# Start-up: weight scale factors computed in two passes, with the w_qkv load and its pass moved to the front

A Trainium2 kernel in raw Bass, reviewed for correctness before it was run.

## The reference

~~~python
import numpy as np
import jax
import jax.numpy as jnp
def _softmax(x, axis=-1):
    return jax.nn.softmax(x, axis=axis)
def _gelu(x):
    return jax.nn.gelu(x, approximate=True)
def _silu(x):
    return jax.nn.silu(x)
def _sigmoid(x):
    return jax.nn.sigmoid(x)
def _layernorm(x, axis=-1, eps=1e-05):
    m = jnp.mean(x, axis=axis, keepdims=True)
    v = jnp.var(x, axis=axis, keepdims=True)
    return (x - m) / jnp.sqrt(v + eps)
def _scatter_add(tgt, idx, src, axis=0):
    return tgt.at[idx].add(src)
def _segment_sum(src, seg, n):
    return jax.ops.segment_sum(src, seg, n)
kernel_name = 'mk_conv_preact_d2_conv_nhwc512_r2_5e03ec'
def setup_inputs(seed: int=0):
    np.random.seed(seed)
    _w = jnp.asarray
    def _rec_inputs():
        import jax
        import jax.numpy as jnp
        _gk = jax.random.key(seed)
        x = -0.0003929 + 0.9999 * jax.random.normal(jax.random.fold_in(_gk, 1), (8, 32, 32, 256), jnp.float32)
        return x
    x = _rec_inputs()
    def _L0_conv_setup():
        import jax, jax.numpy as jnp
        import numpy as np
        DIM = 256
        NUM_HEADS = 8
        B, NW, W = (8, 32, 32)
        key = jax.random.key(seed)
        k1, k2, k3 = jax.random.split(key, 3)
        x = jax.random.normal(k1, (B, NW, W, DIM), dtype=jnp.float32)
        w_qkv = jax.random.normal(k2, (DIM, 3 * DIM), dtype=jnp.float32) * DIM ** (-0.5)
        w_proj = jax.random.normal(k3, (DIM, DIM), dtype=jnp.float32) * DIM ** (-0.5)
        b_proj = jnp.zeros((DIM,), dtype=jnp.float32)
        return {'x': x, 'w_qkv': w_qkv, 'w_proj': w_proj, 'b_proj': b_proj}
    _L0_conv_all = _L0_conv_setup()
    _L0_conv_in = {k: v for k, v in _L0_conv_all.items() if k in ('w_qkv', 'w_proj', 'b_proj')}
    del _L0_conv_all
    def _L1_conv_setup():
        import jax, jax.numpy as jnp
        import numpy as np
        key = jax.random.key(seed)
        k1, k2, k3, k4, k5 = jax.random.split(key, 5)
        B, H, W, C = (4, 32, 32, 256)
        ratio = 8
        d = C // ratio
        x = jax.random.normal(k1, (B, H, W, C), dtype=jnp.float32)
        Wq = jax.random.normal(k2, (C, d), dtype=jnp.float32) * np.sqrt(2.0 / C)
        Wk = jax.random.normal(k3, (C, d), dtype=jnp.float32) * np.sqrt(2.0 / C)
        Wv = jax.random.normal(k4, (C, C), dtype=jnp.float32) * np.sqrt(2.0 / C)
        gamma = jax.random.normal(k5, (1,), dtype=jnp.float32)
        return {'x': x, 'Wq': Wq, 'Wk': Wk, 'Wv': Wv, 'gamma': gamma}
    _L1_conv_all = _L1_conv_setup()
    _L1_conv_in = {k: v for k, v in _L1_conv_all.items() if k in ('Wq', 'Wk', 'Wv', 'gamma')}
    del _L1_conv_all
    return {'x': x, 'L0_conv_w_qkv': _L0_conv_in['w_qkv'], 'L0_conv_w_proj': _L0_conv_in['w_proj'], 'L0_conv_b_proj': _L0_conv_in['b_proj'], 'L1_conv_Wq': _L1_conv_in['Wq'], 'L1_conv_Wk': _L1_conv_in['Wk'], 'L1_conv_Wv': _L1_conv_in['Wv'], 'L1_conv_gamma': _L1_conv_in['gamma']}
def reference(x, L0_conv_w_qkv, L0_conv_w_proj, L0_conv_b_proj, L1_conv_Wq, L1_conv_Wk, L1_conv_Wv, L1_conv_gamma):
    import jax
    import jax.numpy as jnp
    def _L0_conv_ref(x, w_qkv, w_proj, b_proj):
        import jax, jax.numpy as jnp
        import numpy as np
        DIM = 256
        NUM_HEADS = 8
        B, NW, W = (8, 32, 32)
        batch, nw, w, dim = x.shape
        heads = NUM_HEADS
        dh = dim // heads
        scale = dh ** (-0.5)
        qkv = jnp.einsum('bnwc,cd->bnwd', x, w_qkv)
        qkv = qkv.reshape(batch, nw, w, 3, heads, dh)
        qkv = jnp.transpose(qkv, (3, 0, 4, 1, 2, 5))
        q, k, v = (qkv[0], qkv[1], qkv[2])
        attn = jnp.einsum('bhnqd,bhnkd->bhnqk', q, k) * scale
        attn = jax.nn.softmax(attn, axis=-1)
        out = jnp.einsum('bhnqk,bhnkd->bhnqd', attn, v)
        out = out.reshape(batch, nw, w, dim)
        return jnp.einsum('bnwc,cd->bnwd', out, w_proj) + b_proj
    def _L1_conv_ref(x, Wq, Wk, Wv, gamma):
        import jax, jax.numpy as jnp
        import numpy as np
        B, H, W, C = x.shape
        N = H * W
        q = jnp.einsum('bhwc,cd->bhwd', x, Wq).reshape(B, N, -1)
        k = jnp.einsum('bhwc,cd->bhwd', x, Wk).reshape(B, N, -1)
        v = jnp.einsum('bhwc,cd->bhwd', x, Wv).reshape(B, N, C)
        energy = jnp.einsum('bid,bjd->bij', k, q)
        attn = jax.nn.softmax(energy, axis=-1)
        out = jnp.einsum('bij,bjc->bic', attn, v)
        out = out.reshape(B, H, W, C)
        return gamma * out
    def _gn(v, G=32, eps=1e-05):
        B_, H_, W_, C_ = v.shape
        g = v.reshape(B_, H_, W_, G, C_ // G)
        m = jnp.mean(g, axis=(1, 2, 4), keepdims=True)
        s = jnp.var(g, axis=(1, 2, 4), keepdims=True)
        return ((g - m) / jnp.sqrt(s + eps)).reshape(v.shape)
    def _ln_c(v, eps=1e-06):
        m = jnp.mean(v, axis=-1, keepdims=True)
        s = jnp.var(v, axis=-1, keepdims=True)
        return (v - m) / jnp.sqrt(s + eps)
    def _ln_t(v, eps=1e-05):
        m = jnp.mean(v, axis=-1, keepdims=True)
        s = jnp.var(v, axis=-1, keepdims=True)
        return (v - m) / jnp.sqrt(s + eps)
    def _to_tokens(v):
        B_, H_, W_, C_ = v.shape
        return v.reshape(B_, H_ * W_, C_)
    def _from_tokens(t, like):
        return t.reshape(like.shape)
    x = x + _L0_conv_ref(_gn(x), L0_conv_w_qkv, L0_conv_w_proj, L0_conv_b_proj)
    x = x + _L1_conv_ref(_gn(x), L1_conv_Wq, L1_conv_Wk, L1_conv_Wv, L1_conv_gamma)
    return x
_drawn_inputs = setup_inputs
def setup_inputs(seed=0):
    import zlib
    import numpy as np
    out = dict(_drawn_inputs(seed))
    spreads = {'L0_conv_b_proj': (0.0, 0.1)}
    factors = {}
    for name, (base, spread) in spreads.items():
        noise = np.random.default_rng([zlib.crc32(name.encode()), seed]).standard_normal(out[name].shape)
        drawn = base * np.exp(spread * noise) if base else spread * noise
        out[name] = jnp.asarray(drawn.astype(out[name].dtype))
    for name, factor in factors.items():
        out[name] = (out[name] * factor).astype(out[name].dtype)
    return out
~~~

## The kernel before

This version passed the check below.

Parts that the change does not touch are left out, as marked.

~~~python
import concourse.bass as bass
from concourse import mybir
from contextlib import ExitStack
F32 = mybir.dt.float32
F16 = mybir.dt.float16
ALU = mybir.AluOpType
ACT = mybir.ActivationFunctionType
X = mybir.AxisListType.X
P = 128
IMAGES, TOKENS, CH = 8, 1024, 256
TILES = TOKENS // P
CT = CH // P
CHUNK = 512
CHUNKS = TOKENS // CHUNK
TPC = CHUNK // P
HEADS, DH = 8, 32
WIN = 32
GROUP = 8
DVE_HIGH = (1, 3, 4)
VCOL = CH + 2
EPS = 1e-5
ROW_SCALE = 2.0 ** 15
def nth(b, per, n):
    return b * per + n
def build(nc, x, w_qkv, w_proj, b_proj, wq1, wk1, wv1, gamma, ident_d, group_d, masks_d, out):
    x_v = x.rearrange("b (t y) w c -> b t (y w) c", t=TILES)
    out_v = out.rearrange("b (t y) w c -> b t (y w) c", t=TILES)
    with ExitStack() as ctx:
        def sb(name, shape, dt=F32):
            return ctx.enter_context(nc.sbuf_tensor(name, shape, dt))
        def sem(name):
            return ctx.enter_context(nc.semaphore(name))
# ... lines 33 to 95 left out
        pa = ctx.enter_context(nc.psum_tensor("pa", [P, 4, CHUNK], F32))
        pb = ctx.enter_context(nc.psum_tensor("pb", [P, 4, CHUNK], F32))
# ... lines 98 to 228 left out
        def value_bank(b, j):
            return pb[:, 2 + j % 2, :]
        def qk_bank(b, c):
            return pb[:, 2 + c, :] if last_image(b) else pb[:, c, :]
        def energy_T_banks(b, jt):
            return pb[:, 2:4, :] if last_image(b) and jt % 2 == 1 else pb[:, 0:2, :]
        def split3(out_ap, lhs, rhs, start=True, stop=True):
            (lh, ll), (rh, rl) = lhs, rhs
            nc.tensor.matmul(out_ap, lh, rh, start=start, stop=False)
            nc.tensor.matmul(out_ap, lh, rl, start=False, stop=False)
            return nc.tensor.matmul(out_ap, ll, rh, start=False, stop=stop)
        def last_image(b):
            return isinstance(b, int) and b == IMAGES - 1
        def next_to_last(b):
            return isinstance(b, int) and b == IMAGES - 2
        def result_bank(b, it):
            if last_image(b):
                return pa[:, it, :] if it < 4 else pb[:, it - 4, :]
            if next_to_last(b) and not 4 <= it < 6:
                return pa[:, it if it < 4 else it - 4, :]
            return pb[:, 2 + it % 2, :]
        def out_banks(g):
            return pa[:, 2 * g:2 * g + 2, :].rearrange("p a (n i us) -> p (a n) us i", i=4, us=8)
# ... lines 252 to 258 left out
        def k_spread(eng, b, c):
# ... lines 260 to 262 left out
            eng.nop(nofuse=True)
            cols = slice(c * CHUNK, (c + 1) * CHUNK)
            for r in range(4):
                rows = slice(32 * r, 32 * r + 32)
                eng.dma_start(diag[rows, :, r, cols], qkT[rows, 2:4, cols]).then_inc(a_kd[c], 16)
        def p_spread(eng, b, c, ws=range(4)):
            eng.wait_ge(a_pt, nth(b, 2, c + 1))
# ... lines 270 to 272 left out
            for w in ws:
                rows = slice(32 * w, 32 * w + 32)
                eng.dma_start(diag[rows, c, w, :], pT[rows, c, :]).then_inc(a_pd[c], 16)
        def a_regroup_part(eng, landed, u, ns):
            eng.wait_ge(a_ol, nth(0, 2, 2))
            eng.nop(nofuse=True)
            for n in ns:
                r, s = 2 * u + n // 4, n % 4
                eng.dma_start(o_dst[32 * s:32 * s + 32, r], o_src[32 * r:32 * r + 32, :, s]).then_inc(landed[u], 16)
        def a_regroup(eng, landed, b, rs):
            eng.wait_ge(a_ol, nth(b, 2, 2))
            eng.nop(nofuse=True)
            after(eng, a_y, nth(b, 4, 0))
            eng.nop(nofuse=True)
            for r in rs:
                for s in range(4):
                    eng.dma_start(o_dst[32 * s:32 * s + 32, r], o_src[32 * r:32 * r + 32, :, s]).then_inc(landed, 16)
        def b_stacks(eng, landed, b, ns=range(4)):
            eng.wait_ge(b_qkl, nth(b, 2, 2))
            eng.nop(nofuse=True)
            after(eng, b_st, nth(b, 8, 0))
            eng.nop(nofuse=True)
            for n in ns:
                to, frm = ((q_stack[0:64, :], qk_hl[0:64, :]), (k_stack[32:96, :], qk_hl[64:128, :]),
                           (q_stack[64:96, :], qk_hl[0:32, :]), (k_stack[0:32, :], qk_hl[64:96, :]))[n]
                eng.dma_start(to, frm).then_inc(landed, 16)
        block = ctx.enter_context(nc.Block())
        @block.sync
        def _(sp):
            sp.dma_start(ident[:], ident_d).then_inc(s_turn, 16)
            def load(b):
                for c in range(CHUNKS):
                    after(sp, n_["a"]["tr"], nth(b, 4, 0))
                    sp.nop(nofuse=True)
                    after(sp, a_xb, nth(b, 1, 0))
                    sp.nop(nofuse=True)
                    src = x_v[b] if isinstance(b, int) else x_v[bass.ds(b, 1)].rearrange("o t p c -> (o t) p c")
                    sp.dma_start(xin[:, c * TPC:(c + 1) * TPC, :],
                                 src[c * TPC:(c + 1) * TPC].rearrange("t p c -> p t c")).then_inc(a_load[c], 16)
            def first(i, b, o, m, f):
                if m: p_spread(sp, i + 1, 0)
                if o: store_pair(sp, i - 1, 0)
                if m: p_spread(sp, i + 1, 1)
                for j in (1, 2):
                    if o: store_pair(sp, i - 1, j)
            def second(i, b, o, m, f):
                more = f and not (isinstance(i, int) and i + 3 >= IMAGES)
                if m: a_regroup(sp, a_ox, i + 1, (0, 1) if last_image(i + 1) else range(4))
                if more and not m: load(i + 3)
                if f: k_spread(sp, i + 2, 0)
                if f: k_spread(sp, i + 2, 1)
                if more and m: load(i + 3)
                if m: b_stacks(sp, b_stack, i + 1, (0, 2) if last_image(i + 1) else range(4))
            sp.dma_start(xin[:, 0:TPC, :], x_v[0, 0:TPC].rearrange("t p c -> p t c")).then_inc(a_load[0], 16)
            for n, w in enumerate((wq1, wq1, wk1, wk1)):
                sp.dma_start(wqk1_f[:, :, n * 32:(n + 1) * 32], w.rearrange("(a p) n -> p a n", p=P)).then_inc(s_wqk1, 16)
            sp.dma_start(wp_f, w_proj.rearrange("(a p) n -> p a n", p=P)).then_inc(s_wp, 16)
            load(1)
            sp.wait_ge(s_pool, 2)
            sp.nop(nofuse=True)
            k_spread(sp, 0, 0)
            k_spread(sp, 0, 1)
            p_spread(sp, 0, 0, (0, 1))
            p_spread(sp, 0, 1, (0, 1))
            k_spread(sp, 1, 0)
            for u in range(2):
                a_regroup_part(sp, a_fx, u, (0, 3, 6))
            k_spread(sp, 1, 1)
            load(2)
            b_stacks(sp, b_stack, 0, (0, 2))
            p_spread(sp, 1, 0)
            p_spread(sp, 1, 1)
            all_steps(sp, first, second)
            for j in range(4):
                sp.wait_ge(b_out[j], nth(IMAGES, 16, 0))
        @block.tensor
        def _(pe):
            def transposes(k, b, jobs):
                u = bufs[k]
                for j in jobs:
                    c, ct = divmod(j, CT)
                    if k == "a":
                        pe.wait_ge(a_load[c], nth(b, 16, 16))
                        if image(b, 1):
                            pe.wait_ge(s_unit, 1)
                        else:
                            after(pe, a_sub, nth(b, 2, 0))
                    else:
                        pe.wait_ge(a_x1, nth(b, 4, 2 * (c + 1)))
                        if j < 2:
                            after(pe, b_vl, nth(b, 4, j - 1))
                        else:
                            pe.wait_ge(u["s_xt"], nth(b, 4, j - 1))
                    for t in range(TPC):
                        last = nc.tensor.transpose(turn_bank(k, b, j)[:, t * P:(t + 1) * P],
                                                   u["src"][:, c * TPC + t, ct * P:(ct + 1) * P], ident[:])
                    last.then_inc(u["s_tr"], 1)
            def group_mean(k, b):
                u = bufs[k]
                pe.wait_ge(u["s_mv"], nth(b, 2, 2))
                nc.tensor.matmul(group_bank(k, b, 0), group_avg[:], u["mv"][:, :, 0], start=True, stop=True).then_inc(u["s_gm"], 1)
            def group_var(k, b):
                u = bufs[k]
                pe.wait_ge(u["s_var"], nth(b, 1, 1))
                nc.tensor.matmul(group_bank(k, b, 1), group_avg[:], u["e"][:], start=True, stop=True).then_inc(u["s_gv"], 1)
            def project_T(out_ap, wh, wl, cols, c, nh, nl):
                tok = slice(c * CHUNK, (c + 1) * CHUNK)
                for ct in range(CT):
                    last = split3(out_ap, (wh[:, ct, cols], wl[:, ct, cols]), (nh[:, ct, tok], nl[:, ct, tok]),
                                  start=(ct == 0), stop=(ct == CT - 1))
                return last
            def project(out_ap, lhs, wh, wl, cols):
                for ct in range(CT):
                    last = split3(out_ap, (lhs[0][:, ct], lhs[1][:, ct]), (wh[:, ct, cols], wl[:, ct, cols]),
                                  start=(ct == 0), stop=(ct == CT - 1))
                return last
            def a_project_qk(b, c, ds):
                for d in ds:
# ... lines 391 to 399 left out
                    else:
                        pe.wait_ge(a_x1, nth(b, 4, d - 3))
                    project_T(pa[:, d, :], wqkv_h, wqkv_l, slice(d * P, (d + 1) * P), c, a_nh, a_nl).then_inc(a_qk, 1)
            def a_project_v(b, js):
                for j in js:
# ... lines 405 to 412 left out
                    for t in range(2):
                        tok = slice((2 * j + t) * P, (2 * j + t + 1) * P)
                        last = project(pb[:, j % 2, t * CH:(t + 1) * CH], (a_nh[:, :, tok], a_nl[:, :, tok]),
                                       wqkv_h, wqkv_l, slice(2 * CH, 3 * CH))
                    last.then_inc(a_v, 1)
            def a_scores(b, cs=range(CHUNKS)):
# ... lines 419 to 426 left out
                for t in range(cs[0] * TPC, (cs[-1] + 1) * TPC):
                    for g in range(2):
                        for w in range(4):
                            n = t * 4 + w
                            tok = slice(n * WIN, (n + 1) * WIN)
                            col = (2 * (t % 2) + g) * P
                            last = nc.tensor.matmul(pa[32 * w:32 * w + 32, t // 2, col:col + P].rearrange("p (r k) -> p r k", r=4),
# ... lines 434 to 482 left out
            def b_project_qk(b, b_next, c):
# ... lines 484 to 488 left out
                else:
                    after(pe, b_exp, nth(b, 8, 0))
                project_T(qk_bank(b, c), wqk1_h, wqk1_l, slice(0, P), c, b_nh, b_nl).then_inc(b_qk, 1)
            def b_project_v(b, js):
                for j in js:
# ... lines 494 to 609 left out
            def next_to_last_second(i):
# ... lines 611 to 626 left out
                outputs_behind(i, (0, 1, 2), range(4))
                group_mean("b", i + 1)
                outputs_behind(i, (3,), (0, 1))
                group_var("b", i + 1)
# ... lines 631 to 646 left out
            def second(i, b, o, m, f):
# ... lines 648 to 655 left out
                if b: b_energy_T(i, 1)
                if f: a_project_qk(i + 2, 0, (1,))
                if b and not f: b_project_v(i, (3,))
                if b: b_energy_T(i, 2)
                if f: a_project_qk(i + 2, 0, (2, 3))
                if b: b_energy_T(i, 3)
                if f: a_project_qk(i + 2, 1, (0,))
                if b: b_energy_T(i, 4)
                if b and f and not image(i, 0): b_project_v(i, (3,))
                if f: a_project_qk(i + 2, 1, (1,))
                if b: b_energy_T(i, 5)
                if m: a_projection(i + 1, f, (0, 1))
                if b: b_energy_T(i, 6)
                if m: a_projection(i + 1, f, (2,))
                if m: transposes("b", i + 1, (0, 1))
                if m: a_projection(i + 1, f, (3,))
                if b: b_energy_T(i, 7)
                if f: a_project_qk(i + 2, 1, (2,))
                if f: a_project_qk(i + 2, 1, (3,))
                if m: transposes("b", i + 1, (2, 3))
                for j in range(4):
                    if m and j == 2: group_var("b", i + 1)
                    if f: a_project_v(i + 2, (j,))
                    if m and j == 0: group_mean("b", i + 1)
                if f: a_scores(i + 2)
                for c in range(CHUNKS):
                    if m: b_project_qk(i + 1, f, c)
            pe.wait_ge(s_turn, 16)
            transposes("a", 0, range(4))
            pe.wait_ge(s_group, 16)
            group_mean("a", 0)
            group_var("a", 0)
            pe.wait_ge(s_wmax, 1)
            nc.tensor.transpose(pb[0:5, 0, 0:P], wmax[:], ident[:]).then_inc(s_wmaxT, 1)
            pe.wait_ge(s_diag, 1)
            nc.tensor.matmul(pb[:, 1, 0:5], ones5[:], wmax_diag[:], start=True, stop=True).then_inc(s_unit_ps, 1)
            transposes("a", 1, range(4))
            pe.wait_ge(s_ready, 1)
            a_project_qk(0, 0, range(4))
            a_project_qk(0, 1, (0, 1))
            group_mean("a", 1)
            a_project_qk(0, 1, (2, 3))
            a_project_v(0, (0,))
            group_var("a", 1)
            a_project_v(0, (1, 2, 3))
            a_scores(0)
            a_project_qk(1, 0, range(4))
            a_project_v(1, (0,))
            a_project_qk(1, 1, range(4))
            a_project_v(1, (1,))
            a_output(0, True, 0)
            a_output(0, True, 1)
            a_project_v(1, (2, 3))
            a_scores(1, (0,))
            pe.wait_ge(s_ready, 5)
            a_projection(0, True, range(4))
            transposes("b", 0, (0, 1))
            a_scores(1, (1,))
            transposes("b", 0, (2, 3))
            group_mean("b", 0)
            group_var("b", 0)
            pe.wait_ge(s_pool, 6)
            pe.wait_ge(s_ident, 1)
            for c in range(CHUNKS):
                b_project_qk(0, True, c)
# ... lines 721 to 723 left out
            b_project_v(0, (2,))
            group_mean("a", 2)
            b_project_v(0, (3,))
            b_energy(0, 1, True)
# ... lines 728 to 736 left out
        def _(act):
            def copy_T(k, b, jobs):
                u = bufs[k]
                for j in jobs:
# ... lines 741 to 744 left out
                    nc.scalar.activation(u["xT"][:, ct, c * CHUNK:(c + 1) * CHUNK], turn_bank(k, b, j), ACT.Copy).then_inc(u["s_xt"], 1)
            def normalise(k, b, chunks=range(CHUNKS)):
                u = bufs[k]
                act.wait_ge(u["s_nb"], nth(b, 1, 1))
# ... lines 749 to 758 left out
            def a_copy_q(b, c):
                for d in range(2):
                    act.wait_ge(a_qk, nth(b, 8, 4 * c + d + 1))
                    after(act, a_s, nth(b, 2, 0))
                    nc.scalar.activation(qkT[:, d, c * CHUNK:(c + 1) * CHUNK], pa[:, d, :], ACT.Copy, scale=f_q[:, 0:1]).then_inc(a_qe, 1)
            def a_copy_v(b, js):
                for j in js:
                    act.wait_ge(a_v, nth(b, 4, j + 1))
                    after(act, a_o, nth(b, 1, 0))
                    nc.scalar.activation(v_tok[:, 2 * j:2 * j + 2, :].rearrange("p t n -> p (t n)"), pb[:, j % 2, :], ACT.Copy).then_inc(a_ve, 1)
            def a_exponential(b, c):
                act.wait_ge(a_sub, nth(b, 2, c + 1))
# ... lines 771 to 786 left out
            def b_rows_in(b):
                act.wait_ge(b_row, nth(b, 1, 1))
                nc.scalar.activation(k_stack[96:98, :], pb[96:98, 0:2, :].rearrange("p a n -> p (a n)"), ACT.Copy).then_inc(b_rows, 1)
            def b_exponential(b, jt):
                act.wait_ge(b_st, nth(b, 8, jt + 1))
                after(act, b_el, nth(b, 8, jt - 1))
                src = energy_T_banks(b, jt).rearrange("p a n -> p (a n)")
                if jt not in DVE_HIGH:
                    nc.scalar.activation(e_h[:, jt, :], src, ACT.Exp, scale=f_energy[:, 0:1])
                nc.scalar.activation(e32[:, jt % 2, :], src, ACT.Exp, scale=f_energy[:, 0:1]).then_inc(b_exp, 1)
            def b_scaled(b, it):
                if last_image(b) and it == 7: return
# ... lines 799 to 804 left out
            def first(i, b, o, m, f):
                if m: a_exponential(i + 1, 1)
                if o: b_scaled(i - 1, 0)
                if f: copy_T("a", i + 2, range(4))
                for it in range(1, 5):
                    if o: b_scaled(i - 1, it)
                if f: normalise("a", i + 2, (0,))
                if o: b_scaled(i - 1, 5)
                if f: normalise("a", i + 2, (1,))
                if o: b_scaled(i - 1, 6)
                if m: a_out_high(i + 1)
                if o: b_scaled(i - 1, 7)
                if last_image(i): b_v_high(i, range(3))
            def second(i, b, o, m, f):
# ... lines 819 to 828 left out
                if f: a_copy_q(i + 2, 0)
                if b: b_exponential(i, 3)
                if b: b_exponential(i, 4)
                if b and f and not image(i, 0): b_v_high(i, (3,))
                if f: a_copy_q(i + 2, 1)
                if next_to_last(i):
                    copy_T("b", i + 1, range(4))
                    b_exponential(i, 5)
                    normalise("b", i + 1)
                    b_exponential(i, 6)
                    b_qk_high(i + 1)
                    b_exponential(i, 7)
                    return
                if b: b_exponential(i, 5)
                if b: b_exponential(i, 6)
                if m: copy_T("b", i + 1, (0, 1))
                if b: b_exponential(i, 7)
                if m: copy_T("b", i + 1, (2, 3))
                if f: a_copy_v(i + 2, (0, 1, 2))
                if m: normalise("b", i + 1, (0,))
                if f: a_copy_v(i + 2, (3,))
                if m: normalise("b", i + 1, (1,))
                if m: b_qk_high(i + 1)
                if f: a_exponential(i + 2, 0)
            act.dma_start(xin[:, TPC:, :], x_v[0, TPC:].rearrange("t p c -> p t c")).then_inc(a_load[1], 16)
            act.dma_start(group_avg[:], group_d).then_inc(s_group, 16)
            act.dma_start(bias[:], b_proj.rearrange("(o n) -> o n", o=1).broadcast_to([P, CH])).then_inc(s_bias, 16)
            act.dma_start(wqkv_f, w_qkv.rearrange("(a p) n -> p a n", p=P)).then_inc(s_wqkv, 16)
            act.dma_start(masks[:], masks_d).then_inc(s_const, 16)
            act.dma_start(gam[:], gamma.rearrange("(o n) -> o n", o=1).broadcast_to([P, 1])).then_inc(s_const, 16)
            act.dma_start(wv1_f, wv1.rearrange("(a p) n -> p a n", p=P)).then_inc(s_wv1, 16)
            def weights_high(ns):
                for n in ns:
                    w, h, l, u = scaled[n]
                    nc.scalar.activation(h, w, ACT.Copy, scale=unit_inv[:, u:u + 1]).then_inc(s_high, 1)
            copy_T("a", 0, range(4))
            normalise("a", 0, (0,))
            act.wait_ge(s_unit, 1)
            weights_high((0,))
            normalise("a", 0, (1,))
            a_copy_q(0, 0)
            copy_T("a", 1, range(4))
            a_copy_q(0, 1)
            a_copy_v(0, (0, 1))
            weights_high(range(1, 5))
            a_copy_v(0, (2, 3))
            normalise("a", 1, (0,))
            a_exponential(0, 0)
            normalise("a", 1, (1,))
            a_exponential(0, 1)
            a_copy_q(1, 0)
            p_spread(act, 0, 0, (2, 3))
            p_spread(act, 0, 1, (2, 3))
            a_copy_q(1, 1)
            a_out_high(0)
            a_copy_v(1, (0, 1))
            for u in range(2):
                a_regroup_part(act, a_fx, u, (1, 4, 7))
            a_copy_v(1, (2, 3))
            copy_T("b", 0, range(4))
            a_exponential(1, 0)
            normalise("b", 0)
            a_exponential(1, 1)
            b_qk_high(0)
            copy_T("a", 2, (0, 1, 2))
            b_stacks(act, b_stack, 0, (1, 3))
            copy_T("a", 2, (3,))
            b_v_high(0, range(4))
            normalise("a", 2)
            a_out_high(1)
            all_steps(act, first, second)
        @block.vector
        def _(dve):
            def stats(k, b, chunks=range(CHUNKS)):
                u = bufs[k]
                for c in chunks:
# ... lines 905 to 911 left out
                for ct in range(CT):
                    nc.vector.bn_aggr(u["mv"][:, ct, :], u["st"][:, ct].rearrange("p c s -> p (c s)")).then_inc(u["s_mv"], 1)
            def group_mean(k, b):
                u = bufs[k]
                dve.wait_ge(u["s_gm"], nth(b, 1, 1))
                nc.vector.tensor_scalar(u["gm"][:], group_bank(k, b, 0), -1.0, None, ALU.mult).then_inc(u["s_gmc"], 1)
                dve.wait_ge(u["s_gmc"], nth(b, 1, 1))
                nc.vector.tensor_tensor(u["d"][:], u["mv"][:, :, 0], u["gm"][:], ALU.add).then_inc(u["s_dev"], 1)
                dve.wait_ge(u["s_dev"], nth(b, 1, 1))
                nc.vector.tensor_tensor(u["e"][:], u["d"][:], u["d"][:], ALU.mult).then_inc(u["s_sq"], 1)
                dve.wait_ge(u["s_sq"], nth(b, 1, 1))
                nc.vector.tensor_tensor(u["e"][:], u["e"][:], u["mv"][:, :, 1], ALU.add).then_inc(u["s_var"], 1)
            def group_scale(k, b):
                u = bufs[k]
                dve.wait_ge(u["s_gv"], nth(b, 1, 1))
                nc.vector.tensor_scalar(u["ve"][:], group_bank(k, b, 1), EPS, None, ALU.add).then_inc(u["s_ve"], 1)
            def b_norm_split(b):
                for c in range(CHUNKS):
                    for ct in range(CT):
                        j = c * CT + ct
                        cols = slice(c * CHUNK, (c + 1) * CHUNK)
                        dve.wait_ge(n_["b"]["xn"], nth(b, 4, j + 1))
                        after(dve, b_v, nth(b, 4, 0))
                        nc.vector.tensor_copy(b_nh[:, ct, cols], b_xT[:, ct, cols]).then_inc(n_["b"]["nh"], 1)
                        dve.wait_ge(n_["b"]["nh"], nth(b, 4, j + 1))
                        nc.vector.tensor_tensor(b_nl[:, ct, cols], b_xT[:, ct, cols], b_nh[:, ct, cols], ALU.subtract).then_inc(n_["b"]["nl"], 1)
            def a_copy_k(b, c):
                for d in range(2, 4):
# ... lines 940 to 942 left out
            def a_row_max(b, c):
                dve.wait_ge(a_s, nth(b, 2, c + 1))
                s = pa[:, 2 * c:2 * c + 2, :].rearrange("p a (n k) -> p (a n) k", k=WIN)
                nc.vector.tensor_reduce(a_rmax[:, c, :], s, X, ALU.max).then_inc(a_max, 1)
            def a_subtract(b, c):
                s = pa[:, 2 * c:2 * c + 2, :].rearrange("p a (n k) -> p (a n) k", k=WIN)
# ... lines 949 to 956 left out
            def a_row_sum(b, c):
                dve.wait_ge(a_exp, nth(b, 2, c + 1))
                nc.vector.tensor_reduce(a_rsum[:, c, :], s32[:, c, :].rearrange("p (n k) -> p n k", k=WIN), X, ALU.add).then_inc(a_sum, 1)
                dve.wait_ge(a_sum, nth(b, 2, c + 1))
                nc.vector.reciprocal(a_rinv[:, c, :], a_rsum[:, c, :]).then_inc(a_inv, 1)
            def a_transpose(b, c):
                dve.wait_ge(a_prob, nth(b, 2, c + 1))
# ... lines 964 to 968 left out
            def a_residual(b, js):
                dve.wait_ge(a_xb, nth(b, 1, 1))
                after(dve, n_["b"]["tr"], nth(b, 4, 0))
                for j in js:
                    after(dve, b_copy, nth(b, 4, j - 3))
                    dve.wait_ge(a_y, nth(b, 4, j + 1))
                    nc.vector.scalar_tensor_tensor(x1[:, 2 * j:2 * j + 2, :].rearrange("p t n -> p (t n)"), proj_bank(b, j), f_proj[:, 0:1],
                                                   xb[:, 2 * j:2 * j + 2, :].rearrange("p t n -> p (t n)"), ALU.mult, ALU.add).then_inc(a_x1, 1)
            def b_qk_low(b, cs=range(CHUNKS)):
                after(dve, b_stack, nth(b, 64, 0))
                for c in cs:
                    dve.wait_ge(b_qkh, nth(b, 2, c + 1))
                    cols = slice(c * CHUNK, (c + 1) * CHUNK)
                    nc.vector.scalar_tensor_tensor(qk_hl[:, cols], qk_h[:, cols], masks[:, 0:1], qk_bank(b, c),
                                                   ALU.mult, ALU.add).then_inc(b_qkl, 1)
            def b_v_low(b, js):
                for j in js:
# ... lines 986 to 988 left out
            def b_maximum(b, it):
                dve.wait_ge(b_s, nth(b, 8, it + 1))
                nc.vector.tensor_reduce(max_neg[:, it:it + 1], energy_banks(b, it).rearrange("p a n -> p (a n)"),
                                        X, ALU.max, negate=True).then_inc(b_max, 1)
            def b_max_split(b):
                dve.wait_ge(b_max, nth(b, 8, 8))
                nc.vector.tensor_scalar(max_hl[:, :, 0], max_neg[:], 1.0 / ROW_SCALE, None, ALU.mult).then_inc(b_mxh, 1)
                dve.wait_ge(b_mxh, nth(b, 1, 1))
                nc.vector.scalar_tensor_tensor(max_hl[:, :, 1], max_neg[:], 1.0 / ROW_SCALE, max_hl[:, :, 0],
                                               ALU.mult, ALU.subtract).then_inc(b_mxl, 1)
            def b_exp_low(b, jt):
                dve.wait_ge(b_exp, nth(b, 8, jt + 1))
# ... lines 1001 to 1004 left out
            def b_factor(b, it):
                dve.wait_ge(b_pv, nth(b, 8, it + 1))
                nc.vector.reciprocal(y_inv[:, it:it + 1], result_bank(b, it)[:, CH:CH + 1]).then_inc(b_yinv, 1)
                dve.wait_ge(b_yinv, nth(b, 8, it + 1))
                nc.vector.tensor_tensor(y_fac[:, it:it + 1], y_inv[:, it:it + 1], f_out[:, 0:1], ALU.mult).then_inc(b_yfac, 1)
            def b_finish(b, it):
                dve.wait_ge(b_yfac, nth(b, 8, it + 1))
                dve.wait_ge(b_copy, nth(b, 4, it // 2 + 1))
                dve.wait_ge(b_y, nth(b, 8, it))
                nc.vector.scalar_tensor_tensor(y[:, it, :], result_bank(b, it)[:, 0:CH], y_fac[:, it:it + 1], y[:, it, :],
                                               ALU.mult, ALU.add).then_inc(b_y, 1)
            def last_first(i):
                b_maximum(i, 0)
# ... lines 1018 to 1034 left out
            def first(i, b, o, m, f):
# ... lines 1036 to 1053 left out
                if b: b_maximum(i, 4)
                if f: group_scale("a", i + 2)
                if b: b_maximum(i, 5)
                if o: b_factor(i - 1, 5)
# ... lines 1058 to 1063 left out
            def next_to_last_second(i):
# ... lines 1065 to 1074 left out
                a_residual(i + 1, (2, 3))
                stats("b", i + 1)
                group_mean("b", i + 1)
                group_scale("b", i + 1)
                b_exp_low(i, 4)
                b_norm_split(i + 1)
# ... lines 1081 to 1084 left out
            def second(i, b, o, m, f):
# ... lines 1086 to 1098 left out
                if b: b_exp_low(i, 4)
                if b and f and not image(i, 0): b_v_low(i, (3,))
                if m: a_residual(i + 1, (0,))
                if b: b_exp_low(i, 5)
                if m: a_residual(i + 1, (1, 2))
                if b: b_exp_low(i, 6)
                if m: a_residual(i + 1, (3,))
                if m: stats("b", i + 1, (0,))
                if f: a_copy_k(i + 2, 1)
                if m: stats("b", i + 1, (1,))
                if m: group_mean("b", i + 1)
                if b: b_exp_low(i, 7)
                if m: group_scale("b", i + 1)
                if m: b_norm_split(i + 1)
                if f: a_maximum(i + 2, 0)
                if m: b_qk_low(i + 1)
            chain = [0]
            def link(ins):
                chain[0] += 1
                ins.then_inc(s_chain, 1)
                dve.wait_ge(s_chain, chain[0])
            def weight_maximum(ns):
                for n, w, landed, count in ((0, wqkv_f, s_wqkv, 16), (1, wp_f, s_wp, 16), (2, wqk1_f[:, :, 0:32], s_wqk1, 64),
                                            (3, wqk1_f[:, :, 64:96], s_wqk1, 64), (4, wv1_f, s_wv1, 16))[ns]:
                    dve.wait_ge(landed, count)
                    last = nc.vector.tensor_reduce(wmax[:, n:n + 1], w, mybir.AxisListType.XY, ALU.max, apply_absolute_value=True)
                return last
            stats("a", 0)
            group_mean("a", 0)
            weight_maximum(slice(0, 1))
            group_scale("a", 0)
            weight_maximum(slice(1, 5)).then_inc(s_wmax, 1)
            dve.wait_ge(s_turn, 16)
            nc.vector.tensor_copy(ident_h[:], ident[:]).then_inc(s_ident, 1)
            dve.wait_ge(s_const, 32)
            dve.wait_ge(s_wmaxT, 1)
            link(nc.vector.tensor_reduce(wmax_all[:], pb[0:5, 0, 0:P], X, ALU.max))
            link(nc.vector.tensor_scalar(wmax_all[:], wmax_all[:], 1e-30, 2.0, ALU.max, ALU.mult))
            link(nc.vector.memset(ones5[:], 1.0))
            nc.vector.tensor_scalar(wmax_diag[:], ident[0:5, 0:5], wmax_all[:, 0:1], None, ALU.mult).then_inc(s_diag, 1)
            dve.wait_ge(s_unit_ps, 1)
            link(nc.vector.tensor_copy(unit[:], pb[:, 1, 0:5]))
            nc.vector.reciprocal(unit_inv[:], unit[:]).then_inc(s_unit, 1)
            link(nc.vector.scalar_tensor_tensor(f_q[:], unit[:, 0:1], DH ** -0.5, unit[:, 0:1], ALU.mult, ALU.mult))
            link(nc.vector.tensor_tensor(f_proj[:], unit[:, 0:1], unit[:, 1:2], ALU.mult))
            link(nc.vector.tensor_tensor(f_energy[:], unit[:, 2:3], unit[:, 3:4], ALU.mult))
            link(nc.vector.tensor_tensor(f_out[:], unit[:, 4:5], gam[:], ALU.mult))
            def weights_low(ns):
                for n in ns:
                    w, h, l, u = scaled[n]
                    dve.wait_ge(s_high, n + 1)
                    nc.vector.scalar_tensor_tensor(l, w, unit_inv[:, u:u + 1], h, ALU.mult, ALU.subtract).then_inc(s_ready, 1)
            weights_low((0,))
            a_copy_k(0, 0)
            stats("a", 1)
            group_mean("a", 1)
            a_copy_k(0, 1)
            group_scale("a", 1)
            weights_low(range(1, 5))
            a_maximum(0, 0)
            a_maximum(0, 1)
            a_row_sum(0, 0)
            a_row_sum(0, 1)
            a_copy_k(1, 0)
            a_transpose(0, 0)
            a_transpose(0, 1)
            a_copy_k(1, 1)
            a_out_low(0, 0)
            a_out_low(0, 1)
            a_row_max(1, 0)
            a_residual(0, range(4))
            a_subtract(1, 0)
            stats("b", 0)
            group_mean("b", 0)
            group_scale("b", 0)
            a_row_sum(1, 0)
            b_norm_split(0)
            a_maximum(1, 1)
            b_qk_low(0, (0,))
            a_transpose(1, 0)
            b_qk_low(0, (1,))
            a_row_sum(1, 1)
            b_v_low(0, (0,))
            stats("a", 2, (0,))
            b_v_low(0, (1,))
            b_maximum(0, 0)
            stats("a", 2, (1,))
            group_mean("a", 2)
            b_v_low(0, (2,))
            group_scale("a", 2)
            b_v_low(0, (3,))
            b_maximum(0, 1)
# ... lines 1191 to 1196 left out
        def _(pool):
            def rstd(k, b):
# ... lines 1199 to 1201 left out
                pool.wait_ge(u["s_r"], nth(b, 1, 1))
                nc.gpsimd.tensor_tensor(u["nb"][:], u["gm"][:], u["r"][:], ALU.mult).then_inc(u["s_nb"], 1)
            def a_norm_low(b, chunks):
                for c in chunks:
                    for ct in range(CT):
                        j = c * CT + ct
                        cols = slice(c * CHUNK, (c + 1) * CHUNK)
                        pool.wait_ge(n_["a"]["nh"], nth(b, 4, j + 1))
                        pool.nop(nofuse=True)
                        pool.wait_ge(n_["a"]["xn"], nth(b, 4, j + 1))
                        pool.nop(nofuse=True)
                        nc.gpsimd.tensor_tensor(a_nl[:, ct, cols], a_xT[:, ct, cols], a_nh[:, ct, cols], ALU.subtract).then_inc(n_["a"]["nl"], 1)
            def add_bias(b):
                for c in range(CHUNKS):
# ... lines 1216 to 1218 left out
            def a_probabilities(b, c):
                pool.wait_ge(a_inv, nth(b, 2, c + 1))
                v = s32[:, c, :].rearrange("p (n k) -> p n k", k=WIN)
                nc.gpsimd.tensor_tensor(v, v, a_rinv[:, c, :].unsqueeze(2).broadcast_to([P, 32, WIN]), ALU.mult).then_inc(a_prob, 1)
            def b_keep(b, j):
                pool.wait_ge(a_x1, nth(b, 4, j + 1))
# ... lines 1225 to 1285 left out
_INS = ["x", "L0_conv_w_qkv", "L0_conv_w_proj", "L0_conv_b_proj", "L1_conv_Wq", "L1_conv_Wk", "L1_conv_Wv", "L1_conv_gamma"]
def kernel(**inputs):
# ... lines 1288 to 1300 left out
    args = [nc.dram_tensor(name, a.shape, _mybir.dt.from_np(a.dtype), kind="ExternalInput").ap() for name, a in arrays.items()]
    out = nc.dram_tensor("out_0", (IMAGES, 32, 32, CH), _mybir.dt.float32, kind="ExternalOutput").ap()
# ... lines 1303 to 1306 left out
~~~

## The change

Before the change, the scales of all five weights were found in one pass, after the statistics of image 0 and after every weight had landed. The change loads `w_qkv` first on the sync queue and derives its scale alone, so ScalarE can split that weight before it starts on image 0. A second pass handles the other four weights after image 0's group statistics. Each pass has its own pair of PSUM banks in `pb`, and `s_wmax`, `s_wmaxT`, `s_diag`, `s_unit_ps` and `s_unit` now count to two.

~~~diff
--- before.py
+++ after.py
@@ -298,8 +298,9 @@
                 eng.dma_start(to, frm).then_inc(landed, 16)
         block = ctx.enter_context(nc.Block())
         @block.sync
         def _(sp):
+            sp.dma_start(wqkv_f, w_qkv.rearrange("(a p) n -> p a n", p=P)).then_inc(s_wqkv, 16)
             sp.dma_start(ident[:], ident_d).then_inc(s_turn, 16)
             def load(b):
                 for c in range(CHUNKS):
                     after(sp, n_["a"]["tr"], nth(b, 4, 0))
@@ -353,9 +354,9 @@
                     c, ct = divmod(j, CT)
                     if k == "a":
                         pe.wait_ge(a_load[c], nth(b, 16, 16))
                         if image(b, 1):
-                            pe.wait_ge(s_unit, 1)
+                            pe.wait_ge(s_unit, 2)
                         else:
                             after(pe, a_sub, nth(b, 2, 0))
                     else:
                         pe.wait_ge(a_x1, nth(b, 4, 2 * (c + 1)))
@@ -679,17 +680,21 @@
                     if m and j == 0: group_mean("b", i + 1)
                 if f: a_scores(i + 2)
                 for c in range(CHUNKS):
                     if m: b_project_qk(i + 1, f, c)
+            def weight_unit(k, ns):
+                n = len(ns)
+                pe.wait_ge(s_wmax, k + 1)
+                nc.tensor.transpose(pb[0:n, 2 * k, 0:P], wmax[:, ns[0]:ns[-1] + 1], ident[:]).then_inc(s_wmaxT, 1)
+                pe.wait_ge(s_diag, k + 1)
+                nc.tensor.matmul(pb[:, 2 * k + 1, 0:n], ones5[0:n, :], wmax_diag[0:n, 0:n], start=True, stop=True).then_inc(s_unit_ps, 1)
             pe.wait_ge(s_turn, 16)
+            weight_unit(0, (0,))
             transposes("a", 0, range(4))
             pe.wait_ge(s_group, 16)
             group_mean("a", 0)
             group_var("a", 0)
-            pe.wait_ge(s_wmax, 1)
-            nc.tensor.transpose(pb[0:5, 0, 0:P], wmax[:], ident[:]).then_inc(s_wmaxT, 1)
-            pe.wait_ge(s_diag, 1)
-            nc.tensor.matmul(pb[:, 1, 0:5], ones5[:], wmax_diag[:], start=True, stop=True).then_inc(s_unit_ps, 1)
+            weight_unit(1, (1, 2, 3, 4))
             transposes("a", 1, range(4))
             pe.wait_ge(s_ready, 1)
             a_project_qk(0, 0, range(4))
             a_project_qk(0, 1, (0, 1))
@@ -852,25 +857,24 @@
                 if f: a_exponential(i + 2, 0)
             act.dma_start(xin[:, TPC:, :], x_v[0, TPC:].rearrange("t p c -> p t c")).then_inc(a_load[1], 16)
             act.dma_start(group_avg[:], group_d).then_inc(s_group, 16)
             act.dma_start(bias[:], b_proj.rearrange("(o n) -> o n", o=1).broadcast_to([P, CH])).then_inc(s_bias, 16)
-            act.dma_start(wqkv_f, w_qkv.rearrange("(a p) n -> p a n", p=P)).then_inc(s_wqkv, 16)
             act.dma_start(masks[:], masks_d).then_inc(s_const, 16)
             act.dma_start(gam[:], gamma.rearrange("(o n) -> o n", o=1).broadcast_to([P, 1])).then_inc(s_const, 16)
             act.dma_start(wv1_f, wv1.rearrange("(a p) n -> p a n", p=P)).then_inc(s_wv1, 16)
             def weights_high(ns):
                 for n in ns:
                     w, h, l, u = scaled[n]
                     nc.scalar.activation(h, w, ACT.Copy, scale=unit_inv[:, u:u + 1]).then_inc(s_high, 1)
-            copy_T("a", 0, range(4))
-            normalise("a", 0, (0,))
             act.wait_ge(s_unit, 1)
             weights_high((0,))
-            normalise("a", 0, (1,))
+            copy_T("a", 0, range(4))
+            normalise("a", 0)
             a_copy_q(0, 0)
             copy_T("a", 1, range(4))
             a_copy_q(0, 1)
             a_copy_v(0, (0, 1))
+            act.wait_ge(s_unit, 2)
             weights_high(range(1, 5))
             a_copy_v(0, (2, 3))
             normalise("a", 1, (0,))
             a_exponential(0, 0)
@@ -1122,34 +1126,39 @@
                                             (3, wqk1_f[:, :, 64:96], s_wqk1, 64), (4, wv1_f, s_wv1, 16))[ns]:
                     dve.wait_ge(landed, count)
                     last = nc.vector.tensor_reduce(wmax[:, n:n + 1], w, mybir.AxisListType.XY, ALU.max, apply_absolute_value=True)
                 return last
-            stats("a", 0)
-            group_mean("a", 0)
-            weight_maximum(slice(0, 1))
-            group_scale("a", 0)
-            weight_maximum(slice(1, 5)).then_inc(s_wmax, 1)
-            dve.wait_ge(s_turn, 16)
-            nc.vector.tensor_copy(ident_h[:], ident[:]).then_inc(s_ident, 1)
-            dve.wait_ge(s_const, 32)
-            dve.wait_ge(s_wmaxT, 1)
-            link(nc.vector.tensor_reduce(wmax_all[:], pb[0:5, 0, 0:P], X, ALU.max))
-            link(nc.vector.tensor_scalar(wmax_all[:], wmax_all[:], 1e-30, 2.0, ALU.max, ALU.mult))
-            link(nc.vector.memset(ones5[:], 1.0))
-            nc.vector.tensor_scalar(wmax_diag[:], ident[0:5, 0:5], wmax_all[:, 0:1], None, ALU.mult).then_inc(s_diag, 1)
-            dve.wait_ge(s_unit_ps, 1)
-            link(nc.vector.tensor_copy(unit[:], pb[:, 1, 0:5]))
-            nc.vector.reciprocal(unit_inv[:], unit[:]).then_inc(s_unit, 1)
-            link(nc.vector.scalar_tensor_tensor(f_q[:], unit[:, 0:1], DH ** -0.5, unit[:, 0:1], ALU.mult, ALU.mult))
-            link(nc.vector.tensor_tensor(f_proj[:], unit[:, 0:1], unit[:, 1:2], ALU.mult))
-            link(nc.vector.tensor_tensor(f_energy[:], unit[:, 2:3], unit[:, 3:4], ALU.mult))
-            link(nc.vector.tensor_tensor(f_out[:], unit[:, 4:5], gam[:], ALU.mult))
             def weights_low(ns):
                 for n in ns:
                     w, h, l, u = scaled[n]
                     dve.wait_ge(s_high, n + 1)
                     nc.vector.scalar_tensor_tensor(l, w, unit_inv[:, u:u + 1], h, ALU.mult, ALU.subtract).then_inc(s_ready, 1)
+            def weight_unit(k, ns):
+                n, cols = len(ns), slice(ns[0], ns[-1] + 1)
+                dve.wait_ge(s_wmaxT, k + 1)
+                link(nc.vector.tensor_reduce(wmax_all[0:n, :], pb[0:n, 2 * k, 0:P], X, ALU.max))
+                link(nc.vector.tensor_scalar(wmax_all[0:n, :], wmax_all[0:n, :], 1e-30, 2.0, ALU.max, ALU.mult))
+                nc.vector.tensor_scalar(wmax_diag[0:n, 0:n], ident[0:n, 0:n], wmax_all[0:n, 0:1], None, ALU.mult).then_inc(s_diag, 1)
+                dve.wait_ge(s_unit_ps, k + 1)
+                link(nc.vector.tensor_copy(unit[:, cols], pb[:, 2 * k + 1, 0:n]))
+                nc.vector.reciprocal(unit_inv[:, cols], unit[:, cols]).then_inc(s_unit, 1)
+            link(nc.vector.memset(ones5[:], 1.0))
+            weight_maximum(slice(0, 1)).then_inc(s_wmax, 1)
+            dve.wait_ge(s_turn, 16)
+            nc.vector.tensor_copy(ident_h[:], ident[:]).then_inc(s_ident, 1)
+            weight_unit(0, (0,))
+            stats("a", 0)
+            group_mean("a", 0)
+            weight_maximum(slice(1, 3))
+            group_scale("a", 0)
+            weight_maximum(slice(3, 5)).then_inc(s_wmax, 1)
+            dve.wait_ge(s_const, 32)
+            link(nc.vector.scalar_tensor_tensor(f_q[:], unit[:, 0:1], DH ** -0.5, unit[:, 0:1], ALU.mult, ALU.mult))
             weights_low((0,))
+            weight_unit(1, (1, 2, 3, 4))
+            link(nc.vector.tensor_tensor(f_proj[:], unit[:, 0:1], unit[:, 1:2], ALU.mult))
+            link(nc.vector.tensor_tensor(f_energy[:], unit[:, 2:3], unit[:, 3:4], ALU.mult))
+            link(nc.vector.tensor_tensor(f_out[:], unit[:, 4:5], gam[:], ALU.mult))
             a_copy_k(0, 0)
             stats("a", 1)
             group_mean("a", 1)
             a_copy_k(0, 1)
~~~

## The check

The check is the build for the chip, then a run in the instruction-level simulator with its race detector on. The run must end, and the outputs must be finite and agree with the reference within bounds. The ways it can end:

A. it passes
B. a data race: two accesses to the same memory (SBUF, PSUM or DRAM) that nothing orders, a PSUM bank conflict among them
C. a semaphore race: a wait that different increments can meet, or an increment or clear that is not ordered with a wait and can change what the wait sees
D. deadlock or hang: instructions wait on each other for ever, whether the build finds the cycle, the simulator stops, or the run times out
E. NaN or inf turns up in an output or on the way
F. wrong values: finite, but they differ from the reference by more than the check allows
G. a read of memory that was never written or still holds another tile's data, or an access out of bounds
H. the build refuses the kernel: no space, an operand or instruction that the hardware rules do not allow, or a check of the builder such as low-precision accumulation
I. the chip stops the program with an error

## The review, before the run

**PSUM banks.** This is the riskiest area. Pass k writes `pb[0:n, 2 * k, 0:P]` and `pb[:, 2 * k + 1, 0:n]`, so pass 0 uses banks 0 and 1 and pass 1 uses banks 2 and 3.

- Pass 0: after its matmul into bank 1, TensorE runs straight into `transposes("a", 0, range(4))` while VectorE still copies bank 1 into `unit`. This is safe only if image 0's `turn_bank` is not bank 1 of `pb`. Its definition is not shown. The wait for image 0 is the same `after(pe, a_sub, ...)` branch as for images 2 and up. `a_sub` frees the score banks, which are in `pa`. Only image 1 waits on `s_unit`, which fits image 1 alone turning in `pb`. This place deserves the least trust.
- Pass 1: banks 2 and 3 could hold group results of image 0. TensorE waits for `s_wmax` 2, carried by `weight_maximum(slice(3, 5))`, which follows `group_scale("a", 0)` on VectorE. Those reads are over.
- Image 1's transposes wait for `s_unit` 2. That increment is on the second reciprocal, after the linked copy from bank 3. All four `pb` banks are then free.
- Within a pass, the bank-0 (or bank-2) reduce is linked before `s_diag`, and the matmul waits for `s_diag`.

**Small buffers.**
- `wmax`: column 0 is written before `s_wmax` 1, and columns 1 to 4 before `s_wmax` 2. TensorE reads exactly those columns.
- `wmax_diag`: pass 1 rewrites it after VectorE has met `s_unit_ps` 1, so the first matmul has read it. The full n×n block is written each time.
- `ones5` is set and linked first, and TensorE reaches it through `s_diag`.
- `wmax_all` and `unit`: each read-after-write on VectorE goes through `link`.
- `unit_inv[:, 0:1]` is read by ScalarE after `s_unit` 1 and columns 1 to 4 after the new `act.wait_ge(s_unit, 2)`. `weights_low` reads it behind `s_high`, which follows those waits.

**Factors.**
- `f_q` is linked before `weights_low((0,))`. `a_copy_q(0, 0)` needs `a_qk`, which needs `s_ready` 1.
- `f_energy` now comes after `s_ready` 1 but before `weights_low(range(1, 5))`. The energies come after `pe.wait_ge(s_ready, 5)`, so `b_exponential` is ordered.
- `f_proj` and `f_out` are used by VectorE only and are linked. `gam` is covered by `s_const` 32.

**Counts.** `s_wmax`, `s_wmaxT`, `s_diag`, `s_unit_ps` and `s_unit` each get two increments from one engine, and the waits ask for k + 1. `s_chain` uses a running count, so moving links leaves its counts right. `s_wqkv` still gets one DMA of 16.

**Deadlock.**
- VectorE first needs `s_wqkv`, `s_turn` and TensorE's pass 0. TensorE reaches pass 0 after `s_turn` alone.
- ScalarE's wait for `s_unit` 1 is met before `stats("a", 0)`, so `copy_T` can feed the statistics.
- `group_mean` and `group_scale` need TensorE's group matmuls, which precede its pass 1.
- `weights_low((0,))` needs `s_high` 1, which ScalarE gives before `copy_T`.
- TensorE's pass 1 needs `s_wmax` 2, then `s_diag` 2 from VectorE; no circle forms.
- SP's `load(1)` needs image 0's transposes and `a_xb`. ScalarE's `normalise("a", 0)` does not depend on image 1. All weight DMAs are issued before `load(1)` blocks.

**Moved DMA.** `wqkv_f` may be a view of a later buffer, but nothing precedes the load on the sync queue. Its last readers, `weights_high((0,))` and `weights_low((0,))`, still finish before `s_ready` 1. The other weights' last readers keep their place.

**Shapes and numerics.** With n = 1, the transpose goes [128,1] to [1,128]. The matmul is [1,128] by [1,1] into [128,1], fp32 and starting at partition 0. Slices `0:1` and `1:5` of `unit` match `u`. The values equal those of the single pass.

Chances: A 88%, B 5%, C 1%, D 2%, E 0.5%, F 1%, G 1%, H 1%, I 0.5%.

Forecast: A

## The result

The version passed the check. It also gave the right result on a Trainium2 chip.

## An earlier try

An earlier version of this change failed with a data race:

~~~text
RaceCondition: Single-core race (core 0)
READ(f_q) without proper synchronization with prior op WRITE(f_q) which is DVE instruction #30, but this READ is only synchronized with DVE instructions through #29.
Prior Instruction I-6162 : DVE TensorScalarPtr out=[dt.float32@f_q_set:[[1, 128], [1, 1]]] in=[dt.float32@unit_set:[[5, 128], [1, 1]], 0.1767766952966369, dt.float32@unit_set:[[5, 128], [1, 1]]] op0=AluOpType.mult reverse0=False op1=AluOpType.mult reverse1=False apply_transpose=False is_tensor_scalar_addr=False is_scalar_tensor_tensor=True is_tensor_tensor_scan=False negate_second_output=False  update:S[s_chain]++1
Current Instruction I-5121 : ACT Activation wait:S[a_qk]>=1 out=[dt.float32@qkT_set:[[4096, 128], [1, 512]]] in=[dt.float32@pa_set:[[2048, 128], [1, 512]], 0, dt.float32@f_q_set:[[1, 128], [1, 1]], 0] func=ActivationFunctionType.Copy  update:S[a_qe]++1
~~~

From that version to this one:

~~~diff
--- before.py
+++ after.py
@@ -1146,21 +1146,21 @@
             dve.wait_ge(s_turn, 16)
             nc.vector.tensor_copy(ident_h[:], ident[:]).then_inc(s_ident, 1)
             weight_unit(0, (0,))
             stats("a", 0)
             group_mean("a", 0)
             weight_maximum(slice(1, 3))
             group_scale("a", 0)
             weight_maximum(slice(3, 5)).then_inc(s_wmax, 1)
             dve.wait_ge(s_const, 32)
+            link(nc.vector.scalar_tensor_tensor(f_q[:], unit[:, 0:1], DH ** -0.5, unit[:, 0:1], ALU.mult, ALU.mult))
             weights_low((0,))
             weight_unit(1, (1, 2, 3, 4))
-            link(nc.vector.scalar_tensor_tensor(f_q[:], unit[:, 0:1], DH ** -0.5, unit[:, 0:1], ALU.mult, ALU.mult))
             link(nc.vector.tensor_tensor(f_proj[:], unit[:, 0:1], unit[:, 1:2], ALU.mult))
             link(nc.vector.tensor_tensor(f_energy[:], unit[:, 2:3], unit[:, 3:4], ALU.mult))
             link(nc.vector.tensor_tensor(f_out[:], unit[:, 4:5], gam[:], ALU.mult))
             a_copy_k(0, 0)
             stats("a", 1)
             group_mean("a", 1)
             a_copy_k(0, 1)
             group_scale("a", 1)
             weights_low(range(1, 5))
~~~

## Which parts matter

Each of these was run through the same check:

- the change without its part at lines 688 to 691 (from `pe.wait_ge(s_wmax, 1)`) of the kernel before: read memory that it had not written, or went out of bounds ("RuntimeError: Attempt to read data for sbuf tensor wmax_diag (id: 21) accessed memory that's partially uninitialized")
- the change without its part at lines 1126 to 1152 (from `stats("a", 0)`) of the kernel before: deadlocked ("DeadlockException: Deadlock detected! / simulate(): machine quiescent with 58 timeline(s) still parked — deadlock: /   core 0 I-5102: parked on SemWait { wait: SyncWait { sync_type: semaphore, id: 113, ant_name: Some("s_unit"), wait_mode: sem_ge_imm, wait_value: Some(1), wait_reg: None }, receive_overhead_ns: 8 }")

## Why

**`f_q`, which the earlier try settles.** ScalarE reads `f_q` in `a_copy_q(0, 0)`, and in the report that read waits for `a_qk`. That wait reaches VectorE only through TensorE.

- TensorE's `a_project_qk(0, 0, range(4))` comes after `pe.wait_ge(s_ready, 1)`, and `weights_low((0,))` gives that increment.
- In this version the `f_q` instruction stands before `weights_low((0,))`. Its `link` makes VectorE wait on `s_chain` before going on, so `s_ready` 1 implies that `f_q` is written.
- In the earlier try `f_q` stood after `weight_unit(1, (1, 2, 3, 4))`, and the detector reported the read as ordered only through VectorE instruction #29, with the write at #30.
- This fits the printed code. TensorE's image 1 transposes wait for `s_unit` 2, which the second reciprocal gives, and in that version `f_q` came directly after that reciprocal. The `link` on `f_q` was there too, but it makes only VectorE wait on `s_chain`, and no increment that ScalarE's read rested on came after it.

**The second TensorE pass.** `weight_unit(1, (1, 2, 3, 4))` waits for `s_wmax` 2 and `s_diag` 2. Of `wmax_diag` it reads only `[0:n, 0:n]`, the block that VectorE has just written.

- With the old lines left in its place, the waits are `pe.wait_ge(s_wmax, 1)` and `pe.wait_ge(s_diag, 1)`. Pass 0 has already met both.
- The old matmul then reads all of `wmax_diag[:]`, of which pass 0 wrote only the corner `[0:1, 0:1]`. The run stopped on `wmax_diag` as "partially uninitialized".
- By the code, both the count k + 1 and the slice 0:n matter. The run does not separate them.

**The order of the start-up.** TensorE now runs `weight_unit(0, (0,))` before image 0's transposes and group matmuls. ScalarE has `act.wait_ge(s_unit, 1)` before `copy_T("a", 0, range(4))`. VectorE must therefore finish pass 0, up to `s_unit` 1, before its `stats("a", 0)`, and here it does.

With VectorE's old order kept, the code runs like this:

- TensorE: the wait for `s_wmax` 1 in pass 0 stands first, and `group_mean("a", 0)` later.
- VectorE: `stats("a", 0)`, which needs ScalarE's `copy_T("a", 0, range(4))`, stands first. The only `s_wmax` increment stands later, after `group_scale("a", 0)`.

VectorE waits for ScalarE's `copy_T`, and ScalarE waits before it for `s_unit` 1, which VectorE gives only afterwards; TensorE waits for VectorE's `s_wmax`. ScalarE's wait for `s_unit` 1 is a part of that circle. It is the only printed wait for that value, so it matches the parked instruction in the report.

**Banks of `pb`.** Pass 0 uses banks 0 and 1, and pass 1 uses banks 2 and 3. Image 1's transposes wait with `pe.wait_ge(s_unit, 2)`, which follows the linked copy of `pb[:, 2 * k + 1, 0:n]` into `unit`. Leaving that wait at 1 would no longer order the transposes behind pass 1's copy out of bank 3, which could still be running. Whether they touch bank 3 is not printed, and that slip was not run.

**Not settled.** `turn_bank` and `group_bank` are among the lines left out. That image 0's transposes stay clear of bank 1 during pass 0's copy rests on the race detector's clean run. No printed line shows it. For the group results, the printed reads in VectorE's `group_mean("a", 0)` and `group_scale("a", 0)` stand before its second `s_wmax` increment, for which TensorE waits before pass 1. Whether `act.wait_ge(s_unit, 2)` is needed was not run; the path through image 1's transposes may already order it.

## On a chip

The Trainium skill's page "PSUM — Partial Sum Buffer" says that the hardware neither arbitrates nor stalls when two engines access one PSUM bank in the same quadrant at once; it raises an error, and data can be wrong. The check counts a PSUM bank conflict as a data race, and this version passed it. The reported run on a Trainium2 chip also gave the right result. Whether the new order starts up faster is not shown.

## The review in hindsight

The forecast was right. The deciding step was "`f_q` is linked before `weights_low((0,))`. `a_copy_q(0, 0)` needs `a_qk`, which needs `s_ready` 1." That chain is exactly the one the earlier try broke.

Two other steps match the runs with a part left out. "The full n×n block is written each time" covers TensorE's read only while that read is limited to the same block; the run that stopped on `wmax_diag` read the whole buffer. "ScalarE's wait for `s_unit` 1 is met before `stats("a", 0)`" is the order whose loss gave the deadlock.

Only the ranking is worth a note. The review named the PSUM banks as the place that deserves the least trust and treated `f_q` in two short sentences. No shown run failed on the banks, while the moved write of `f_q` was the part that had already gone wrong once. The diff showed that it had moved, and `a_copy_q` showed that its reader has no direct wait on it. The ranking was still fair, since `turn_bank` is not printed, while the `f_q` chain could be followed in the printed code.

## What to carry to other kernels

When a one-pass set-up is split and some results are released earlier, list every value that a reader gets without its own wait, and check that its write is ordered to finish before the increment that releases the reader. A chain semaphore that only the writing engine waits on orders nothing for other engines by itself; they also need a later increment from that engine that they wait for, directly or through another engine. When a semaphore now counts to two, check every remaining wait for one, because the first pass already meets it. When a wait moves ahead of work on one engine, check that the engine giving the increment does not need that work first.
